# A change to a kernel

A Trainium2 kernel in raw Bass. Each change is traced through the code before it is run; then its result is given, and at the end why.

## The inputs

From the reference program:

~~~python
kernel_name = 'mk_xattn_ffn_d2_seqx_r8_df4a0a'
~~~

The reference program's inputs, by name, type and shape:

~~~text
x: float32 [64, 64, 128]
ctx_768: float32 [64, 64, 96]
mask_BxS_bf1: bool [64, 64]
mask_BxS2_bf1: bool [64, 64]
L0_xattn_Wq: float32 [128, 128]
L0_xattn_Wk: float32 [96, 128]
L0_xattn_Wv: float32 [96, 128]
L0_xattn_W_film_in: float32 [128, 256]
L0_xattn_b_film_in: float32 [256]
L0_xattn_W_film_out: float32 [128, 256]
L0_xattn_b_film_out: float32 [256]
L0_xattn_g_norm_in: float32 [128]
L0_xattn_b_norm_in: float32 [128]
L0_xattn_g_norm_out: float32 [128]
L0_xattn_b_norm_out: float32 [128]
L0_xattn_g_ffn: float32 [128]
L0_xattn_b_ffn: float32 [128]
L0_xattn_W1: float32 [128, 512]
L0_xattn_b1: float32 [512]
L0_xattn_W2: float32 [512, 128]
L0_xattn_b2: float32 [128]
L0_xattn_log_dt: float32 [128]
L0_xattn_A_re: float32 [128, 64]
L0_xattn_A_im: float32 [128, 64]
L0_xattn_C_re: float32 [128, 64]
L0_xattn_C_im: float32 [128, 64]
L0_xattn_D_skip: float32 [128]
L0_xattn_mod_gate: float32 []
L0_ffn_rw1: float32 [128, 512]
L0_ffn_rb1: float32 [512]
L0_ffn_rw2: float32 [512, 8]
L0_ffn_rb2: float32 [8]
L0_ffn_ew1: float32 [8, 128, 512]
L0_ffn_eb1: float32 [8, 512]
L0_ffn_ew2: float32 [8, 512, 128]
L0_ffn_eb2: float32 [8, 128]
L1_xattn_Wq: float32 [128, 128]
L1_xattn_bq: float32 [128]
L1_xattn_Wk: float32 [96, 128]
L1_xattn_bk: float32 [128]
L1_xattn_Wv: float32 [96, 128]
L1_xattn_bv: float32 [128]
L1_xattn_Wo: float32 [128, 128]
L1_xattn_bo: float32 [128]
L1_xattn_scale: float32 [1]
L1_ffn_Wg: float32 [8, 128]
L1_ffn_W1: float32 [8, 256, 128]
L1_ffn_b1: float32 [8, 256]
L1_ffn_A1: float32 [8, 16, 128]
L1_ffn_B1: float32 [8, 256, 16]
L1_ffn_W2: float32 [8, 128, 256]
L1_ffn_b2: float32 [8, 128]
L1_ffn_A2: float32 [8, 16, 256]
L1_ffn_B2: float32 [8, 128, 16]
L1_ffn_W3: float32 [8, 256, 128]
L1_ffn_b3: float32 [8, 256]
L1_ffn_A3: float32 [8, 16, 128]
L1_ffn_B3: float32 [8, 256, 16]
~~~

## The kernel

This version passes the check below. Parts that the changes do not touch are left out, as marked.

~~~python
from contextlib import ExitStack
import numpy as np
import concourse.bass as bass
from concourse import mybir
F32 = mybir.dt.float32
U8 = mybir.dt.uint8
I32 = mybir.dt.int32
U32 = mybir.dt.uint32
F32R = mybir.dt.float32r
ALU = mybir.AluOpType
ACT = mybir.ActivationFunctionType
AX = mybir.AxisListType
P = 128
B, T, D = 64, 64, 128
DC = 96
NT = B * T // P
TB = 4
NBLK = NT // TB
# ... lines 19 to 23 left out
KEPT = 8
KERNEL_AT, ROWS_FROM, ROWS = 11, 16, 5
NS = 64
HID = 512
NE = 8
CAP = 512
HE = 256
R = 16
STILE = 256
NTILE = 2 * B * T // STILE + NE - 1
# ... lines 34 to 39 stand in the diff
TWO_PI = 2.0 * np.pi
ROUND = float(1.5 * 2 ** 23)
VEC = {}
# ... lines 43 to 46 left out
    VEC[_name] = (sum(n for _, n in VEC.values()), _n)
NVEC = sum(n for _, n in VEC.values())
class Steps:
    def __init__(self, eng, sem):
        self.eng, self.sem, self.n = eng, sem, 0
    def did(self, ins):
        ins.then_inc(self.sem, 1)
        self.n += 1
    def wait(self):
        self.eng.wait_ge(self.sem, self.n)
    def then(self, ins):
        self.did(ins)
        self.wait()
# ... lines 60 to 67 left out
class Marks:
    def __init__(self, eng, sem):
        self.eng, self.sem, self.n = eng, sem, 0
    def did(self, ins):
        ins.then_inc(self.sem, 1)
        self.n += 1
        return self.n
    def wait(self, n):
        self.eng.wait_ge(self.sem, n)
class Chip:
    def __init__(self, nc, ctx):
        self.nc, self.ctx = nc, ctx
        self.own, self.before = [], []
    def sb(self, name, shape, dt=F32, ctx=None):
        return (ctx or self.ctx).enter_context(self.nc.sbuf_tensor(name, shape, dt))
    def ps(self, name, shape, ctx, dt=F32):
        return ctx.enter_context(self.nc.psum_tensor(name, shape, dt))
    def sem(self, name):
        self.own.append(self.nc.alloc_semaphore(name=name))
        return self.own[-1]
    def end_phase(self, by=None):
# ... lines 89 to 92 left out
        self.own, self.before = [], self.own
class Tile:
    def __init__(self, t, k, j, fixed):
        self.t, self.k, self.j, self.fixed = t, k, j, fixed
    def by(self, d):
        q = self.j + d
        return Tile(self.t + d, self.k + q // 2, q % 2, self.fixed)
    def real(self):
        return not self.fixed or 0 <= self.t < NT
# ... lines 102 to 112 left out
def after(eng, sem, n):
    if not isinstance(n, int) or n > 0:
        eng.wait_ge(sem, n)
def wide(ap, shape):
    return ap.to_broadcast(shape)
def block_statistics(dve, step, src, w):
    for k in range(TB):
        step.did(dve.bn_stats(w["st"][:, k, :], src[:, k, :]))
    step.wait()
    for k in range(TB):
        m = dve.bn_aggr(w["mv"][:, k, :], w["st"][:, k, :])
    return m
def inverse_root(pool, step, w, done):
    v, r = w["v"][:], w["rstd"][:]
    step.then(pool.tensor_scalar(v, w["mv"][:, :, 1], EPS, None, ALU.add))
    n = v.shape[1]
    pool.tensor_tensor(r, v, w["half"][:, 0:n], ALU.pow).then_inc(done, 1)
def normalise_block(dve, out, src, w):
    for k in range(TB):
        m = dve.tensor_scalar(out[:, k, :], src[:, k, :], w["mv"][:, k, 0:1], w["rstd"][:, k:k + 1], ALU.subtract, ALU.mult)
    return m
class Fold:
# ... lines 135 to 138 left out
        self.A, self.G = A, G
        NC = self.NC
        def sb(name, shape, n):
            return [C.sb(f"fold_{name}{j}", shape, ctx=ctx) for j in range(n)]
# ... lines 143 to 146 left out
        self.done = C.sb("fold_done", [P, 2 * NC * P + NC * D], ctx=ctx)
# ... lines 148 to 150 left out
    def load_factors(self, sp, part):
        A, NC = self.A, self.NC
# ... lines 153 to 164 left out
        j, A = e % self.DEPTH, self.A
# ... lines 166 to 222 left out
        pair = "p (b c) n -> p b c n"
# ... lines 224 to 229 left out
        self.zero = units(112, 1)
# ... lines 231 to 242 left out
    def times(self, step, eng, out, a, b, room, n=1):
        t0, t1 = (room[:, k, 0:n, :] if n > 1 else room[:, k, 0, :] for k in range(2))
# ... lines 245 to 267 left out
def setup(nc, C, A, G):
    K = G.kernel
    with ExitStack() as ctx:
# ... lines 271 to 277 left out
        mv, rstd, shift = G.norm["mv"], G.norm["rstd"], G.norm["shift"]
# ... lines 279 to 284 left out
        with nc.Block() as block:
# ... lines 286 to 316 left out
                step = Steps(pool, s["step"])
# ... lines 318 to 401 left out
            def _(dve):
                step = Steps(dve, s["dve"])
                TT, TS = dve.tensor_tensor, dve.tensor_scalar
# ... lines 405 to 444 left out
def first_attention(nc, C, A, G):
    scale = 1.0 / float(np.sqrt(DH0).astype(np.float32))
    with ExitStack() as ctx:
        def two(name, shape):
            return [C.sb(f"{name}{j}", shape, ctx=ctx) for j in range(2)]
        cs = G.ring
        xf, cf = two("xf", [D, P]), two("cf", [DC, P])
        qt, kb = two("qt", [P, P]), G.at0["kb"]
# ... lines 453 to 458 left out
        pss = [C.ps(f"pss{j}", [P, 512], ctx) for j in range(2)]
# ... lines 460 to 486 left out
        with nc.Block() as block:
# ... lines 488 to 534 left out
                    step.then(pool.tensor_tensor(v, v, norm["mv"][:, q, 1], ALU.mult))
# ... lines 536 to 735 left out
            def _(dve):
# ... lines 737 to 763 left out
                def slot(x):
# ... lines 765 to 789 left out
                    if x.real():
                        done += [replace(x, 0, sc[j], h, found) for h in range(3, H0)]
                        for r in range(1, KTOP // 8):
                            found = top(x, r, wk_[j], done)
                            done = [replace(x, r, wk_[j], h, found) for h in range(H0)]
# ... lines 795 to 802 left out
def convolution(nc, C, A, G):
    CH = 16
    NG = D // CH
    with ExitStack() as ctx:
# ... lines 807 to 810 left out
        with nc.Block() as block:
# ... lines 812 to 833 left out
            def _(pe):
                for g in range(NG):
                    after(pe, s["y_film"], g - 3)
                    for c in range(CH):
                        for b2 in range(2):
                            rows = slice(T * b2, T * b2 + T)
# ... lines 840 to 856 left out
def combine_rows(nc, C, G):
    with ExitStack() as ctx:
# ... lines 859 to 867 stand in the diff
            return slice(b * TB, (b + 1) * TB)
        with nc.Block() as block:
            @block.sync
            def _(sp):
                for b in range(NBLK):
                    for k in range(2):
                        sp.dma_start(ya[:, k, tiles(b), :], planes[:, k, tiles(b), :]).then_inc(fetched[b], 16)
            @block.gpsimd
            def _(pool):
                step = Steps(pool, s["pool"])
                for b in range(NBLK + 1):
                    if b < NBLK:
                        pool.wait_ge(s["scaled"], b + 1)
                        pool.tensor_tensor(ya[:, 0, tiles(b), :], ya[:, 0, tiles(b), :], ya[:, 1, tiles(b), :], ALU.add).then_inc(s["pair"], 1)
# ... lines 882 to 914 stand in the diff
                        for k in range(2):
                            for t in range(b * TB, (b + 1) * TB):
                                m = act.activation(ya[:, k, t, :], ya[:, k, t, :], ACT.Copy, scale=G.prob[:, k, t:t + 1])
                        m.then_inc(s["scaled"], 1)
                    if b >= 3:
                        q = b - 3
                        act.wait_ge(s["turned"], q + 1)
                        act.activation(G.XF[:, q * TB * P:(q + 1) * TB * P], pst[q % 2][:], ACT.Copy).then_inc(s["turned_sb"], 1)
# ... lines 923 to 945 left out
def first_mlp_and_router(nc, C, A, G):
    gv, bv = VEC["L0_xattn_g_ffn"][0], VEC["L0_xattn_b_ffn"][0]
    b1, rb1 = VEC["L0_xattn_b1"][0], VEC["L0_ffn_rb1"][0]
    NH = HID // P
    with ExitStack() as ctx:
        def two(name, shape):
            return [C.sb(f"{name}{j}", shape, ctx=ctx) for j in range(2)]
# ... lines 953 to 955 left out
        xs, xf, xf1 = two("mlp_xs", [P, TB, D]), two("mlp_xf", [D, TB * P]), two("rt_xf", [D, TB * P])
# ... lines 957 to 960 left out
        lg = C.sb("rt_lg", [P, NT, NE], ctx=ctx)
        sel = C.sb("rt_sel", [P, NT, NE], ctx=ctx)
        run = [C.sb(f"rt_run{k}", [P, NT, NE], ctx=ctx) for k in range(2)]
        base = C.sb("rt_base", [P, NE], ctx=ctx)
# ... lines 965 to 976 left out
        row = [m[:].rearrange("p c n -> p (c n)").rearrange("p (i r) -> p i r", r=P) for m in (*hs, *rs)]
        pst = C.ps("mlp_pst", [P, TB * P], ctx)
# ... lines 979 to 987 left out
        var, root = ([C.sem(f"mlp_{n}{q}") for q in range(3)] for n in ("var", "root"))
# ... lines 989 to 991 left out
        def tiles(b):
            return slice(b * TB, (b + 1) * TB)
# ... lines 994 to 1006 left out
        with nc.Block() as block:
# ... lines 1008 to 1151 left out
            def _(dve):
# ... lines 1153 to 1155 left out
                    dve.tensor_tensor(lg[:, tiles(b), :], sums, wide(rb2[:].unsqueeze(1), [P, TB, NE]), ALU.add).then_inc(s["lg"], 1)
# ... lines 1157 to 1193 left out
                TS, TT = dve.tensor_scalar, dve.tensor_tensor
# ... lines 1195 to 1218 left out
                    dve.sem_inc(s["sel"], 1)
# ... lines 1220 to 1262 left out
def first_experts(nc, C, A, G):
    eb1 = VEC["L0_ffn_eb1"][0]
    S = CAP // P
    with ExitStack() as ctx:
        w1, w2 = G.ew1, G.ew2
        AHEAD = 4
# ... lines 1269 to 1274 left out
        pst = C.ps("ex_pst", [P, CAP], ctx)
        psy = [C.ps(f"ex_psy{j}", [P, S, D], ctx) for j in range(2)]
        s = {n: C.sem("ex_" + n) for n in ("turned", "turned_sb", "y", "y_sb", "b2", "later", "zero")}
# ... lines 1278 to 1280 left out
        rows = [C.sem(f"ex_rows_loaded{j}") for j in range(AHEAD)]
        kept = [C.sem(f"ex_kept{j}") for j in range(2)]
        with nc.Block() as block:
            @block.sync
            def _(sp):
                sp.dma_start(b2[:], A["L0_ffn_eb2"].rearrange("(a e) d -> a e d", a=1)).then_inc(s["b2"], 16)
                for e in range(2, NE):
# ... lines 1288 to 1294 stand in the diff
                n13, n2 = 2 * HE, HE // P * D
                kept = G.folded.rearrange("e p w -> p e w")
# ... lines 1297 to 1299 left out
                sp.wait_ge(s["zero"], 1)
                for dst, src in later:
                    sp.dma_start(dst, src).then_inc(s["later"], 16)
                sp.wait_ge(s["later"], 16 * len(later))
            @block.gpsimd
            def _(pool):
                def fetch(e):
                    after(pool, s["turned"], e - AHEAD + 1)
                    for k in range(S):
                        pool.indirect_dma_start(xr[e % AHEAD][:, k, :], None, G.rows,
                                                bass.IndirectOffsetOnAxis(ap=G.source[:, S * e + k:S * e + k + 1], axis=0)
                                                ).then_inc(rows[e % AHEAD], 16)
# ... lines 1312 to 1351 left out
            def _(act):
                act.preload_act_table(ACT.Relu)
                for e in range(NE):
                    after(act, s["y"], e - 1)
                    for c in range(4):
                        act.wait_ge(h_ps[c], e + 1)
                        v = eb1 + 4 * e + c
                        act.activation(hs[e % 2][:, c, :], psh[c][:], ACT.Relu, bias=G.vec[:, v:v + 1]).then_inc(h_sb[c], 1)
            @block.vector
            def _(dve):
# ... lines 1362 to 1366 left out
                dve.memset(G.moe["bd"][:], 0.0).then_inc(s["zero"], 1)
                dve.memset(G.moe["gs"][:], 0.0)
                for e in range(NE):
                    dve.wait_ge(s["turned"], e + 1)
                    dve.tensor_copy(xt[e % 2][:], pst[:]).then_inc(s["turned_sb"], 1)
                    if e > 0:
# ... lines 1373 to 1389 stand in the diff
        ones = C.sb("a1_ones", [P, 2, 2, 2, DH1], ctx=ctx)
        vb = two("vb", [P, 2 * NP * 32])
        qt, kr, kb = two("qt", [P, P]), two("kr", [P, P]), two("kb", [P, 2, HG, T])
# ... lines 1393 to 1399 stand in the diff
            ("m0", []), ("m1", []), ("d", []), ("q", []), ("sel", [NE]), ("pos", [NE]))}
        gate = C.sb("r2_gate", [P, 2, NT], ctx=ctx)
        oh, prod = C.sb("r2_oh", [P, NBLK, 2, TB, NE], ctx=ctx), C.sb("r2_prod", [P, NBLK, 2, TB, NE], ctx=ctx)
# ... lines 1403 to 1410 left out
        exp_of, exp_at = (C.sb("r2_" + n, [P, NTILE], ctx=ctx) for n in ("of", "at"))
        gt = C.sb("r2_gt", [P, NBLK, P], ctx=ctx)
        psx = C.ps("a1_psx", [P, 512], ctx)
# ... lines 1414 to 1427 stand in the diff
            whole = vb[j][:]
            return bass.AP(whole.tensor, whole.offset + T * odd * whole.ap[0][0] + DH1 * odd,
                           [[whole.ap[0][0], T], [64, NP], [48, 2], [1, DH1]])
        def tiles(b):
            return slice(b * TB, (b + 1) * TB)
        def part(b):
            return {k: m[:, tiles(b)] for k, m in full.items()} | {"half": G.half}
        def due(x, lag):
            b, rest = divmod(x.t - lag - (TB - 1), TB)
            return b if rest == 0 and 0 <= b < NBLK else None
# ... lines 1438 to 1444 stand in the diff
            return max(0, min(NBLK, (x.t - 1 - lag - (TB - 1)) // TB + 1))
        LG, SEL, PLACE = 4, 5, 6
        LAST = NBLK - 1
        with nc.Block() as block:
            @block.gpsimd
            def _(pool):
                step = Steps(pool, s["pool"])
                step.then(pool.memset(m4[:], 1.0))
                for g in range(4):
                    rows = m4[32 * g:32 * g + 32, :]
                    step.then(pool.affine_select(out=rows, in_=rows, compare_op=ALU.is_ge, fill=0.0,
                                                 base=0, pattern=[[-DH1, HG]], channel_multiplier=1))
                    step.then(pool.affine_select(out=rows, in_=rows, compare_op=ALU.is_ge, fill=0.0,
                                                 base=DH1 - 1, pattern=[[DH1, HG]], channel_multiplier=-1))
                pool.sem_inc(s["zero"], 1)
# ... lines 1460 to 1465 left out
                pool.sem_inc(s["zero"], 1)
                pool.iota(home_i[:], pattern=[[B * T, 2], [1, NT]], base=0, channel_multiplier=NT).then_inc(r["iota"], 1)
                pool.iota(tile_i[:], pattern=[[1, NTILE]], base=0, channel_multiplier=0).then_inc(r["iota"], 1)
                pool.wait_ge(s["ready"], 1)
                def root(b):
                    w = part(b)
                    pool.wait_ge(r["var"], b + 1)
                    step.did(pool.tensor_scalar(w["v"], w["mv"][:, :, 1], EPS, None, ALU.add))
# ... lines 1474 to 1479 stand in the diff
                        pool.wait_ge(s["k_sb"], a.t + 1)
                        after(pool, s["scores"], 2 * (a.t - 1))
                        k = kr[a.j][:].rearrange("p (b k) -> p b k", b=2)
                        for h in range(HG):
                            m = pool.tensor_scalar(kb[a.j][:, :, h, :], k, m4[:, h:h + 1], bk4[:, h:h + 1], ALU.mult, ALU.add)
                            if h < HG - 1:
# ... lines 1486 to 1491 stand in the diff
                    if 0 <= b < NBLK:
                        if t == 0:
                            pool.wait_ge(r["rows"], b + 1)
# ... lines 1495 to 1503 left out
                for b in (LAST - 1, LAST):
                    pool.wait_ge(r["rows"], b + 1)
                    pool.wait_ge(r["slot"], b + 1)
                    for t in range(TB):
                        if b < LAST and t == 2:
                            root(LAST)
                        send(b, t)
                for j in range(NB):
# ... lines 1512 to 1523 stand in the diff
                        after(pe, s["centred"], 2 * g.t)
                        for half in range(2):
                            for b in range(2):
                                for h in range(2):
                                    rows = slice(64 * half + 32 * h, 64 * half + 32 * h + 32)
# ... lines 1529 to 1538 stand in the diff
                            mm = pe.matmul(psx[:, P:2 * P], wk[:], G.ctxT[:, tok], start=True, stop=True)
                        if g.real():
                            heads = wv[:].rearrange("c (k o d) -> c o k d", o=2, d=DH1)
                            for b in range(2):
                                for odd in range(2):
# ... lines 1544 to 1563 stand in the diff
                        after(pe, s["x"], d.t)
                        project(d)
                    if x.real():
                        turn(x)
# ... lines 1568 to 1575 stand in the diff
                            for i in range(4):
                                k = 2 * i + odd
# ... lines 1578 to 1594 stand in the diff
                    pe.matmul(out, G.triu[:], full["sel"][:, tiles(b)].rearrange("p k e -> p (k e)"), start=True, stop=False)
                    pe.matmul(out, G.ones[:], run[:, tiles(b), :].rearrange("p k e -> p (k e)"),
                              start=False, stop=True).then_inc(r["ranks"], 1)
# ... lines 1598 to 1605 stand in the diff
                        after(pe, s["turned_sb"], 2 * x.t + half - 1)
                        for k in range(4):
# ... lines 1608 to 1643 stand in the diff
                    after(pe, r["gt"], half)
                    for k in range(4):
# ... lines 1646 to 1648 left out
                    for b in range(4 * half, 4 * half + 4):
                        pe.wait_ge(s["x"], NT)
                        pe.wait_ge(r["pos"], LAST)
                        after(pe, r["bias_sum"], b - 3)
                        pe.matmul(pss[b // 2 % 2][:, b % 2, :], gt[:, b, :], bd[:].rearrange("p k d -> p (k d)"),
                                  start=True, stop=True).then_inc(r["bias"], 1)
# ... lines 1655 to 1662 stand in the diff
                ident = ACT.Identity
                def exp(g, half):
                    if g.real():
# ... lines 1666 to 1668 left out
                        act.activation(pp[g.j][:, h, :], dd[g.j][:, h, :], ACT.Exp).then_inc(s["exp"], 1)
                def keep_rows(b, k):
                    t = b * TB + k
# ... lines 1672 to 1689 stand in the diff
                            v = psx[T * odd:T * odd + T, 256:384].rearrange("p (k c d) -> p k c d", c=2, d=DH1)
                            m = act.activation(vb_rows(g.j, odd), v, ACT.Copy)
                        m.then_inc(s["v_sb"], 1)
# ... lines 1693 to 1695 left out
                    if due(x, LG) is not None:
                        b = due(x, LG)
                        act.wait_ge(r["root"], b + 1)
# ... lines 1699 to 1708 left out
                def keep_places(b):
                    h = rb[b % NB][:, :, :, D:D + 1].bitcast(U32).rearrange("p k t a -> p k (t a)")
                    act.activation(h, home_i[:, :, tiles(b)], ACT.Copy).then_inc(r["rows"], 1)
                def keep_turned(x):
                    after(act, s["o"], x.t - 1)
# ... lines 1714 to 1730 stand in the diff
                    keep_rows(b, 0)
                    keep_rows(b, 1)
                    second_gate(b)
# ... lines 1734 to 1743 stand in the diff
            @block.vector
            def _(dve):
                step = Steps(dve, r["dve"])
                TS, TT = dve.tensor_scalar, dve.tensor_tensor
                shape = [P, TB, NE]
                iota = wide(G.iota8[:].unsqueeze(1), shape)
                dve.wait_ge(s["zero"], 1)
                TS(bqs[:], G.vec[:, bqi:bqi + 1], sca[:, 0:1], None, ALU.mult)
                TS(bk4[:], m4[:], G.vec[:, bki:bki + 1], None, ALU.mult).then_inc(s["ready"], 1)
                dve.memset(run[:, 0, :], 0.0)
# ... lines 1754 to 1762 stand in the diff
                    w = part(b)
                    lg, e, m, idx = w["lg"], w["e"], w[f"m{k}"], w["idx"]
# ... lines 1765 to 1772 left out
                    step.then(dve.scalar_tensor_tensor(w["lg"], oh[:, b, 0, :, :], TAKEN, w["lg"], ALU.mult, ALU.add))
# ... lines 1774 to 1785 left out
                def place_ranks(b):
                    ranks = rank_place(b).rearrange("p (k e) -> p k e", e=NE)
# ... lines 1788 to 1821 left out
                def slot_of(x):
# ... lines 1823 to 1857 left out
                    if due(x, LG) is not None:
                        dve.wait_ge(r["lg"], due(x, LG) + 1)
# ... lines 1860 to 1864 left out
                def statistics(n):
                    dve.wait_ge(s["x"], n.t + 1)
                    step.did(dve.bn_stats(full["st"][:, n.t, :], G.X[:, n.t, :]))
                def normalise(c):
# ... lines 1869 to 1875 stand in the diff
                    dve.wait_ge(r["var"], b + 1)
                    w = part(b)
                    step.did(TT(w["mc"], across(w["mv"][:, :, 0]), wide(cols[:].unsqueeze(1), shape), ALU.mult))
# ... lines 1879 to 1889 stand in the diff
                    p0, p1 = (wide(gate[:, k, tq].rearrange("p (b t) -> p b t", t=TB).unsqueeze(3), [P, 4, TB, NE]) for k in range(2))
                    step.did(TT(gx[0][:, q], oh[:, q, 0], p0, ALU.mult))
                    step.then(TT(gx[1][:, q], oh[:, q, 1], p1, ALU.mult))
                    TT(gs[:, q, :, 0:NE], gx[0][:, q], gx[1][:, q], ALU.add).then_inc(r["gs"], 1)
                march(slot_of, -1, NT - 1)
                t0, t1, t2, t3 = (Tile(t, t // 2, t % 2, True) for t in range(NT - 4, NT))
                centre_logits(LAST - 1)
                dve.wait_ge(r["lg"], LAST)
# ... lines 1898 to 1912 left out
                m.then_inc(r["var"], 1)
                means(LAST)
                centre_logits(LAST)
                dve.wait_ge(r["lg"], LAST + 1)
# ... lines 1917 to 1920 left out
                gates(0)
                gates(1)
# ... lines 1923 to 1930 stand in the diff
    NX, NW, NY = 12, 8, 6
    WF = 2 * HE + NC * D + 4
    with ExitStack() as ctx:
        def some(n, name, shape, dt=F32):
# ... lines 1935 to 1942 left out
        pst = [C.ps(f"e1_pst{j}", [P, STILE], ctx) for j in range(2)]
        s = {n: C.sem("e1_" + n) for n in ("y", "y_sb", "turned", "x_high", "x_low", "w_high", "w_low", "away")}
# ... lines 1945 to 1947 left out
        rows, weights, kept = ([C.sem(f"e1_{n}{j}") for j in range(k)] for n, k in (("rows", NX), ("weights", NW), ("kept", NY)))
        def w13(i):
            return wf[i % NW][:, 0:2 * HE].rearrange("d (m c p) -> d m c p", m=2, c=NC)
        with nc.Block() as block:
            @block.sync
            def _(sp):
                for i in range(NTILE):
                    e = sp.value_load(G.tiles[0:1, 0, i:i + 1], min_val=0, max_val=NE - 1)
                    row = sp.value_load(G.tiles[0:1, 1, i:i + 1], min_val=0, max_val=SROWS - STILE)
# ... lines 1957 to 2054 left out
def combine_pairs(nc, C, G):
    with ExitStack() as ctx:
# ... lines 2057 to 2060 left out
        def tiles(b):
            return slice(b * TB, (b + 1) * TB)
        with nc.Block() as block:
            @block.sync
            def _(sp):
# ... lines 2066 to 2072 left out
                sp.wait_ge(s["stored"], NBLK * 16)
            @block.vector
            def _(dve):
                for b in range(NBLK):
                    x = G.X[:, tiles(b), :]
                    dve.wait_ge(fetched[b], 2 * 16)
                    dve.tensor_tensor(x, x, ya[:, 0, tiles(b), :], ALU.add).then_inc(s["one"], 1)
                    dve.wait_ge(s["one"], b + 1)
                    dve.tensor_tensor(x, x, ya[:, 1, tiles(b), :], ALU.add).then_inc(s["both"], 1)
class Globals:
    pass
def program(nc, A, out, last=99):
    with ExitStack() as ctx:
        C, G = Chip(nc, ctx), Globals()
        G.kd = nc.dram_tensor("s4d_kernel", (D, P), F32, kind="Internal").ap()
        G.rows = nc.dram_tensor("rows", (B * T, D), F32, kind="Internal").ap()
        G.planes = nc.dram_tensor("planes", (1 + 2 * B * T + NE * CAP, D), F32, kind="Internal").ap()
        G.slots = nc.dram_tensor("expert_slots", (SROWS, ROW), F32, kind="Internal").ap()
# ... lines 2091 to 2097 stand in the diff
        G.triu = C.sb("triu", [P, P])
        G.ones = C.sb("ones", [P, P])
        G.onesrow = C.sb("onesrow", [1, P])
        G.iota8 = C.sb("iota8", [P, NE])
        G.vec = C.sb("vec", [P, NVEC])
        G.tmask = C.sb("tmask", [P, NT])
        G.mg = C.sb("mg", [P, 1])
        G.dt = C.sb("dt", [P, 1])
        G.rstd2 = C.sb("rstd2", [P, NT])
        G.half = C.sb("minus_half", [P, NT])
        G.mlp = {n: C.sb("mlp_" + n, k) for n, k in (("w1", [D, HID]), ("rw1", [D, HID]), ("w2", [P, HID // P, D]),
                 ("rw2", [P, HID // P, 32]), ("b2", [P, D]), ("gout", [P, D]), ("bout", [P, D]), ("rb2", [P, NE]))}
# ... lines 2110 to 2115 left out
            G.wq = C.sb("wq", [P, P], ctx=early)
            G.wk = C.sb("wk", [DC, P], ctx=early)
            G.wv = C.sb("wv", [DC, D], ctx=early)
# ... lines 2119 to 2136 left out
        with ExitStack() as late:
            G.XF = C.sb("XF", [D, B * T], ctx=late)
# ... lines 2139 to 2141 left out
            G.ew2 = [C.sb(f"ew2{j}", [P, 4, D], ctx=late) for j in range(2)]
            if last >= 3:
# ... lines 2144 to 2152 stand in the diff
                C.end_phase(nc.gpsimd)
            if last >= 7:
# ... lines 2155 to 2177 left out
~~~

## The check

Each version is built for the chip and then run in the instruction-level simulator with its race detector on. The run must end, and the outputs must be finite and agree with the reference within bounds. A version can fail by a data race, a semaphore race, a deadlock, NaN or inf, wrong values, a read of memory that it has not written, or a refusal by the build. The simulator fills memory that was never written with NaN and refuses most reads of bytes that still belong to an earlier tile.

## Change 1, to the kernel above

~~~diff
--- before.py
+++ after.py
@@ -34,6 +34,7 @@
 SROWS = (NE - 1) * B * T + NTILE * STILE
 SPARE = 2 * B * T
 ROW = D + 2
+DE = D + NE
 EPS = 1e-5
 MASKED = -1e30
 TAKEN = -3e38
@@ -859,9 +860,17 @@
         ya = C.sb("comb_y", [P, 2, NT, D], ctx=ctx)
         xs = [C.sb(f"comb_xs{j}", [P, TB, D], ctx=ctx) for j in range(2)]
         ln = [{n: C.sb(f"comb_{n}{j}", [P, TB] + k, ctx=ctx) for n, k in (("st", [6]), ("mv", [2]), ("v", []), ("rstd", []))} | {"half": G.half}
-              for j in range(2)]
+              for j in range(4)]
         pst = [C.ps(f"comb_pst{j}", [P, TB * P], ctx) for j in range(2)]
-        s = {n: C.sem("comb_" + n) for n in ("scaled", "pair", "sum", "var", "root", "xs", "turned", "turned_sb", "dve", "pool")}
+        std = [C.sb(f"comb_std{j}", [P, TB], ctx=ctx) for j in range(4)]
+        mc, sl = (C.sb("comb_" + n, [P, TB, NE], ctx=ctx) for n in ("mc", "sl"))
+        wot, cstt = (C.sb("comb_" + n, [P, P], ctx=ctx) for n in ("wot", "cstt"))
+        psc, psd = (C.ps("comb_" + n, [P, 512], ctx) for n in ("psc", "psd"))
+        psl = [C.ps(f"comb_psl{j}", [P, TB * NE], ctx) for j in range(2)]
+        wo, wg, wgt, cst, cols = G.att["wo"], *(G.moe[n] for n in ("wg", "wgt", "cst", "cols"))
+        bvi = VEC["L1_xattn_bv"][0]
+        s = {n: C.sem("comb_" + n) for n in ("scaled", "pair", "sum", "var", "root", "xs", "turned", "turned_sb", "dve", "pool",
+                                             "opened", "wgt", "rows_of", "cst", "cst_turned", "extra", "logits", "base")}
         fetched = [C.sem(f"comb_fetched{b}") for b in range(NBLK)]
         planes = G.planes[1:1 + 2 * B * T, :].rearrange("(k p t) d -> p k t d", k=2, p=P)
         def tiles(b):
@@ -882,33 +891,77 @@
                     if b > 0:
                         pool.wait_ge(s["var"], b)
                         after(pool, s["xs"], b - 2)
-                        inverse_root(pool, step, ln[(b - 1) % 2], s["root"])
+                        w = ln[(b - 1) % 4]
+                        step.then(pool.tensor_scalar(w["v"][:], w["mv"][:, :, 1], EPS, None, ALU.add))
+                        step.then(pool.tensor_tensor(w["rstd"][:], w["v"][:], w["half"][:, 0:TB], ALU.pow))
+                        after(pool, s["base"], b - 4)
+                        pool.tensor_tensor(std[(b - 1) % 4][:], w["v"][:], w["rstd"][:], ALU.mult).then_inc(s["root"], 1)
             @block.vector
             def _(dve):
                 step = Steps(dve, s["dve"])
-                for b in range(NBLK + 1):
+                def base(q):
+                    w = ln[q % 4]
+                    shape = [P, TB, NE]
+                    dve.wait_ge(s["logits"], q + 1)
+                    step.did(dve.tensor_tensor(sl[:], psl[q % 2][:].rearrange("p (k e) -> p k e", e=NE), wide(std[q % 4][:].unsqueeze(2), shape), ALU.mult))
+                    step.then(dve.tensor_tensor(mc[:], wide(w["mv"][:, :, 0].unsqueeze(2), shape), wide(cols[:].unsqueeze(1), shape), ALU.mult))
+                    dve.tensor_tensor(G.XE[:, tiles(q), D:DE], sl[:], mc[:], ALU.add).then_inc(s["base"], 1)
+                    dve.wait_ge(s["base"], q + 1)
+                dve.wait_ge(s["rows_of"], 1)
+                dve.tensor_tensor(cst[:, 0:D], G.att["bo"][:], psd[:, 0:D], ALU.add).then_inc(s["cst"], 1)
+                for b in range(NBLK + 4):
                     if b < NBLK:
                         x = G.X[:, tiles(b), :]
                         dve.wait_ge(s["pair"], b + 1)
                         dve.tensor_tensor(x, x, ya[:, 0, tiles(b), :], ALU.add).then_inc(s["sum"], 1)
                         dve.wait_ge(s["sum"], b + 1)
                         after(dve, s["xs"], b - 1)
-                        block_statistics(dve, step, x, ln[b % 2]).then_inc(s["var"], 1)
-                    if b > 0:
+                    if b >= 4:
+                        base(b - 4)
+                    if b < NBLK:
+                        block_statistics(dve, step, x, ln[b % 4]).then_inc(s["var"], 1)
+                    if 0 < b <= NBLK:
                         q = b - 1
                         dve.wait_ge(s["root"], q + 1)
                         after(dve, s["turned"], q - 1)
-                        normalise_block(dve, xs[q % 2], G.X[:, tiles(q), :], ln[q % 2]).then_inc(s["xs"], 1)
+                        normalise_block(dve, xs[q % 2], G.X[:, tiles(q), :], ln[q % 4]).then_inc(s["xs"], 1)
             @block.tensor
             def _(pe):
-                for b in range(NBLK):
-                    pe.wait_ge(s["xs"], b + 1)
-                    after(pe, s["turned_sb"], b - 1)
-                    for k in range(TB):
-                        mm = pe.transpose(pst[b % 2][:, k * P:(k + 1) * P], xs[b % 2][:, k, :], G.ident[:])
-                    mm.then_inc(s["turned"], 1)
+                pe.matmul(psd[:, 0:D], wide(G.vec[:, bvi:bvi + 1], [P, P]), wo[:, 0:D], start=True, stop=True).then_inc(s["rows_of"], 1)
+                pe.transpose(psc[:, 128:128 + NE], wg[:], G.ident[0:NE, 0:NE])
+                pe.transpose(psc[:, 256:384], wo[:, 0:D], G.ident[:]).then_inc(s["opened"], 1)
+                pe.wait_ge(s["cst"], 1)
+                pe.transpose(psd[:, 0:P], cst[:, 0:D], G.ident[:]).then_inc(s["opened"], 1)
+                pe.wait_ge(s["cst_turned"], 1)
+                pe.matmul(psc[:, 0:NE], G.ones[:], wgt[:], start=True, stop=True)
+                pe.matmul(psc[:, 32:32 + NE], wot[:], wgt[:], start=True, stop=True)
+                pe.matmul(psc[:, 64:64 + NE], cstt[:], wgt[:], start=True, stop=True).then_inc(s["opened"], 1)
+                for b in range(NBLK + 2):
+                    if b < NBLK:
+                        pe.wait_ge(s["xs"], b + 1)
+                        after(pe, s["turned_sb"], b - 1)
+                        for k in range(TB):
+                            mm = pe.transpose(pst[b % 2][:, k * P:(k + 1) * P], xs[b % 2][:, k, :], G.ident[:])
+                        mm.then_inc(s["turned"], 1)
+                    if b > 1:
+                        q = b - 2
+                        pe.wait_ge(s["turned_sb"], q + 1)
+                        after(pe, s["base"], q - 1)
+                        for k in range(TB):
+                            t = q * TB + k
+                            mm = pe.matmul(psl[q % 2][:, k * NE:(k + 1) * NE], G.XF[:, t * P:(t + 1) * P], wgt[:], start=True, stop=True)
+                        mm.then_inc(s["logits"], 1)
             @block.scalar
             def _(act):
+                act.wait_ge(s["opened"], 1)
+                act.activation(wgt[:], psc[:, 128:128 + NE], ACT.Copy)
+                act.activation(wot[:], psc[:, 256:384], ACT.Copy)
+                act.wait_ge(s["opened"], 2)
+                act.activation(cstt[:], psd[:, 0:P], ACT.Copy).then_inc(s["cst_turned"], 1)
+                act.wait_ge(s["opened"], 3)
+                act.activation(cols[:], psc[:, 0:NE], ACT.Copy)
+                act.activation(wo[:, D:DE], psc[:, 32:32 + NE], ACT.Copy)
+                act.activation(cst[:, D:DE], psc[:, 64:64 + NE], ACT.Copy).then_inc(s["extra"], 1)
                 for b in range(NBLK + 3):
                     if b < NBLK:
                         act.wait_ge(fetched[b], 2 * 16)
@@ -1288,7 +1341,7 @@
                     sp.wait_ge(s["y"], e - 1)
                     expert_weights(sp, A, G, e, loaded[e % 2])
                 m = G.att
-                later = [(m["w" + k][:], A["L1_xattn_W" + k]) for k in "qkvo"]
+                later = [(m["w" + k][:, 0:D], A["L1_xattn_W" + k]) for k in "qkvo"]
                 later += [(m["bo"][:], A["L1_xattn_bo"].partition_broadcast(P)), (m["scale"][:], A["L1_xattn_scale"].partition_broadcast(P))]
                 later += [(G.moe["wg"][:], A["L1_ffn_Wg"])]
                 later += [(G.moe["bd"][32 * k:32 * k + NE, k, :], A["L1_ffn_b2"]) for k in range(TB)]
@@ -1373,17 +1426,15 @@
                         keep_rows(e - 1)
                 keep_rows(NE - 1)
 def second_attention_and_router(nc, C, A, G):
-    bqi, bki, bvi = (VEC["L1_xattn_" + n][0] for n in ("bq", "bk", "bv"))
+    bqi, bki = (VEC["L1_xattn_" + n][0] for n in ("bq", "bk"))
     HG = 4
     NP = H1 // 2
     NB = 3
     with ExitStack() as ctx:
         def two(name, shape, dt=F32):
             return [C.sb(f"a1_{name}{j}", shape, dt, ctx=ctx) for j in range(2)]
-        wq, wk, wv, wo, bo, sca = (G.att[n] for n in ("wq", "wk", "wv", "wo", "bo", "scale"))
-        gs, bd, wg, wgt = (G.moe[n] for n in ("gs", "bd", "wg", "wgt"))
-        cst = C.sb("a1_const", [P, D], ctx=ctx)
-        cols = C.sb("r2_cols", [P, NE], ctx=ctx)
+        wq, wk, wv, wo, sca = (G.att[n] for n in ("wq", "wk", "wv", "wo", "scale"))
+        gs, bd, cst, cols = (G.moe[n] for n in ("gs", "bd", "cst", "cols"))
         bqs = C.sb("a1_bqs", [P, 1], ctx=ctx)
         m4 = C.sb("a1_m4", [P, HG], ctx=ctx)
         bk4 = C.sb("a1_bk4", [P, HG], ctx=ctx)
@@ -1393,7 +1444,6 @@
         mx, dd, pp = two("mx", [P, H1]), two("dd", [P, H1, T]), two("pp", [P, H1, T])
         pt = two("pt", [P, NP, P])
         rt, of = two("rt", [P, P]), two("of", [P, P])
-        xf = two("xf", [D, P])
         rb = [C.sb(f"r2_rows{j}", [P, 2, TB, ROW], ctx=ctx) for j in range(NB)]
         full = {n: C.sb("r2_" + n, [P, NT] + k, ctx=ctx) for n, k in (
             ("st", [6]), ("mv", [2]), ("v", []), ("nm", []), ("rstd", []), ("shift", []), ("mc", [NE]), ("lg", [NE]), ("e", [NE]), ("idx", []),
@@ -1414,14 +1464,13 @@
         pss = [C.ps(f"a1_pss{h}", [P, 2, 512], ctx) for h in range(2)]
         psp = [C.ps(f"a1_psp{h}", [P, 4, P], ctx) for h in range(2)]
         pso = C.ps("a1_pso", [P, 512], ctx)
-        psl = pso[:, 384:384 + TB * NE]
-        psr = pso[:, 384 + TB * NE:384 + 2 * TB * NE]
+        psr = pso[:, 448:448 + TB * NE]
         psn = psx[:, 0:NE]
         s = {n: C.sem("a1_" + n) for n in (
-            "ready", "const_ps", "const", "zero", "qkv", "v_sb", "q_sb", "k_sb", "kb",
+            "ready", "zero", "qkv", "based", "v_sb", "q_sb", "k_sb", "kb",
             "scores", "max", "centred", "exp", "turned", "turned_sb", "inverse", "o", "of", "y", "x", "pool")}
         r = {n: C.sem("r2_" + n) for n in (
-            "iota", "wg_ps", "wgt", "xf", "logits", "lg", "var", "root", "rows", "d", "exp", "sel", "ranks", "pos", "counted",
+            "iota", "lg", "var", "root", "rows", "d", "exp", "sel", "ranks", "pos", "counted",
             "slot", "gs", "gturned", "gt", "bias", "bias_sum", "dve")}
         sent = [C.sem(f"r2_sent{j}") for j in range(NB)]
         def vb_rows(j, odd):
@@ -1438,7 +1487,7 @@
         def outcome(t):
             return pss[1][:, 0, :] if t == NT - 1 else pso
         def result(t):
-            return {NT - 3: pss[0][:, 0, P:2 * P], NT - 2: pss[0][:, 1, P:2 * P], NT - 1: pss[0][:, 0, P:2 * P]}.get(t, pso[:, P:2 * P])
+            return {NT - 3: pss[0][:, 0, 0:DE], NT - 2: pss[0][:, 1, 0:DE], NT - 1: pss[0][:, 0, 0:DE]}.get(t, pso[:, 2 * P:2 * P + DE])
         def rank_place(b):
             return {LAST - 1: pss[1][:, 1, 0:TB * NE], LAST: psp[0][:, 0, 0:TB * NE]}.get(b, psr)
         def done(x, lag):
@@ -1474,6 +1523,9 @@
                     step.then(pool.tensor_scalar(w["nm"], w["mv"][:, :, 0], -1.0, None, ALU.mult))
                     step.then(pool.tensor_tensor(w["rstd"], w["v"], w["half"][:, 0:TB], ALU.pow))
                     pool.tensor_tensor(w["shift"], w["nm"], w["rstd"], ALU.mult).then_inc(r["root"], 1)
+                def add_constant(g):
+                    row = G.XE[:, g.t, :]
+                    pool.tensor_tensor(row, row, cst[:], ALU.add).then_inc(s["based"], 1)
                 def slot_of(x):
                     a = x.by(3)
                     if a.real():
@@ -1486,6 +1538,8 @@
                                 step.then(m)
                         m.then_inc(s["kb"], 1)
                         pool.wait_ge(s["kb"], a.t + 1)
+                    if x.by(1).real():
+                        add_constant(x.by(1))
                     if due(x, 3) is not None:
                         root(due(x, 3))
                     b, t = divmod(x.t - PLACE - (TB - 1), TB)
@@ -1512,12 +1566,8 @@
                     pool.wait_ge(sent[j], 2 * TB * 16 * len(range(j, NBLK, NB)))
             @block.tensor
             def _(pe):
-                pe.transpose(psx[:, 384:384 + NE], wg[:], G.ident[0:NE, 0:NE]).then_inc(r["wg_ps"], 1)
-                pe.matmul(pso[:, 384:512], wide(G.vec[:, bvi:bvi + 1], [P, P]), wo[:], start=True, stop=True)
-                pe.wait_ge(r["wgt"], 1)
-                pe.matmul(pso[:, 0:NE], G.ones[:], wgt[:], start=True, stop=True).then_inc(s["const_ps"], 1)
                 def slot_of(x):
-                    a, g, c, d, n, l = x.by(3), x.by(1), x.by(-1), x.by(-2), x.by(-3), x.by(-4)
+                    a, g, c, d = x.by(3), x.by(1), x.by(-1), x.by(-2)
                     if g.real():
                         pe.wait_ge(s["q_sb"], g.t + 1)
                         pe.wait_ge(s["kb"], g.t + 1)
@@ -1529,10 +1579,9 @@
                                     mm = pe.matmul(pss[half][T * b:T * b + T, h, 0:HG * T], qt[g.j][rows, T * b:T * b + T],
                                                    kb[g.j][rows, b, :, :], start=True, stop=True)
                             mm.then_inc(s["scores"], 1)
-                    if a.real() or g.real() or n.real():
+                    if a.real() or g.real():
                         after(pe, s["q_sb"], min(a.t, NT))
                         after(pe, s["v_sb"], min(g.t, NT))
-                        after(pe, r["xf"], n.t)
                         if a.real():
                             tok = slice(a.t * P, a.t * P + P)
                             mm = pe.matmul(psx[:, 0:P], wq[:], G.XF[:, tok], start=True, stop=True)
@@ -1544,20 +1593,14 @@
                                     mm = pe.matmul(psx[T * odd:T * odd + T, 256 + T * b:256 + T * b + T],
                                                    G.ctxT[:, g.t * P + T * b:g.t * P + T * b + T], heads[:, odd],
                                                    start=True, stop=True)
-                        if n.real():
-                            pe.wait_ge(s["x"], n.t + 1)
-                            mm = pe.transpose(psx[:, 384:512], G.X[:, n.t, :], G.ident[:])
                         mm.then_inc(s["qkv"], 1)
                     ranked = due(x, PLACE)
-                    if c.real() or l.real() or ranked is not None:
+                    if c.real() or ranked is not None:
                         after(pe, s["of"], min(c.t, NT))
                         after(pe, s["x"], min(c.t - 1, NT))
-                        after(pe, r["lg"], done(x, LG))
                         after(pe, r["pos"], done(x, PLACE))
                     if c.real():
                         attend(c)
-                    if l.real():
-                        logits(l)
                     if ranked is not None:
                         ranks(ranked)
                     if d.real():
@@ -1568,8 +1611,6 @@
                 def attend(c):
                     pe.wait_ge(s["turned_sb"], 2 * c.t + 2)
                     pe.wait_ge(s["v_sb"], c.t + 1)
-                    if c.t == 0:
-                        pe.wait_ge(s["const"], 1)
                     out = outcome(c.t)
                     for b in range(2):
                         for odd in range(2):
@@ -1578,17 +1619,11 @@
                                 mm = pe.matmul(out[32 * i:32 * i + 32, T * b:T * b + T],
                                                vb[c.j][:, 32 * (NP * b + k):32 * (NP * b + k) + 32],
                                                pt[c.j][:, k, T * b:T * b + T], start=odd == 0, stop=odd == 1)
-                    for b in range(2):
-                        for odd in range(2):
-                            for i in range(4):
-                                mm = pe.matmul(out[32 * i:32 * i + 32, 256 + T * b:256 + T * b + T],
-                                               ones[:, odd].rearrange("p s o d -> p (s o d)"),
-                                               pt[c.j][:, 2 * i + odd, T * b:T * b + T], start=odd == 0, stop=odd == 1)
+                    for odd in range(2):
+                        for i in range(4):
+                            mm = pe.matmul(out[32 * i:32 * i + 32, P:2 * P], ones[:, odd].rearrange("p s o d -> p (s o d)"),
+                                           pt[c.j][:, 2 * i + odd, :], start=odd == 0, stop=odd == 1)
                     mm.then_inc(s["o"], 1)
-                def logits(l):
-                    pe.wait_ge(r["xf"], l.t + 1)
-                    k = l.t % TB
-                    pe.matmul(psl[:, k * NE:(k + 1) * NE], xf[l.j][:], wgt[:], start=True, stop=True).then_inc(r["logits"], 1)
                 def ranks(b):
                     pe.wait_ge(r["sel"], b + 1)
                     out = rank_place(b)
@@ -1598,8 +1633,7 @@
                 def project(d):
                     pe.wait_ge(s["of"], d.t + 1)
                     out = result(d.t)
-                    pe.matmul(out, G.onesrow[:], cst[0:1, :], start=True, stop=False)
-                    pe.matmul(out, of[d.j][:], wo[:], start=False, stop=True).then_inc(s["y"], 1)
+                    pe.matmul(out, of[d.j][:], wo[:], start=True, stop=True).then_inc(s["y"], 1)
                 def turn(x):
                     for half in range(2):
                         pe.wait_ge(s["exp"], 2 * x.t + half + 1)
@@ -1608,36 +1642,22 @@
                             h = 8 * half + 2 * k
                             mm = pe.transpose(psp[half][:, k, :], pp[x.j][:, h:h + 2, :].rearrange("p h k -> p (h k)"), G.ident[:])
                         mm.then_inc(s["turned"], 1)
-                def turn_row(n):
-                    pe.wait_ge(s["x"], n.t + 1)
-                    after(pe, r["xf"], n.t)
-                    pe.transpose(psx[:, 384:512], G.X[:, n.t, :], G.ident[:]).then_inc(s["qkv"], 1)
                 march(slot_of, -3, NT - 1)
                 t0, t1, t2, t3 = (Tile(t, t // 2, t % 2, True) for t in range(NT - 4, NT))
                 turn(t3)
-                pe.wait_ge(s["x"], t0.t + 1)
-                logits(t0.by(-1))
-                pe.wait_ge(s["v_sb"], NT)
-                turn_row(t0)
                 pe.wait_ge(s["centred"], 2 * NT)
                 project(t1)
-                pe.wait_ge(r["lg"], LAST)
+                pe.wait_ge(s["x"], t0.t + 1)
                 attend(t2)
                 attend(t3)
                 ranks(LAST - 1)
-                turn_row(t1)
                 project(t2)
-                pe.wait_ge(s["of"], t2.t + 1)
-                logits(t0)
-                logits(t1)
-                turn_row(t2)
                 pe.wait_ge(s["x"], t1.t + 1)
                 project(t3)
-                logits(t2)
-                turn_row(t3)
-                logits(t3)
                 pe.wait_ge(s["turned_sb"], 2 * NT)
                 ranks(LAST)
+                pe.wait_ge(s["q_sb"], NT)
+                pe.wait_ge(s["v_sb"], NT)
                 pe.matmul(psn, G.ones[:], run[:, NT, :], start=True, stop=True).then_inc(r["counted"], 1)
                 for half in range(2):
                     pe.wait_ge(r["gs"], half + 1)
@@ -1655,8 +1675,6 @@
             @block.scalar
             def _(act):
                 act.preload_act_table(ACT.Exp)
-                act.wait_ge(r["wg_ps"], 1)
-                act.activation(wgt[:], psx[:, 384:384 + NE], ACT.Copy).then_inc(r["wgt"], 1)
                 act.wait_ge(s["ready"], 1)
                 act.wait_ge(s["zero"], 2)
                 act.wait_ge(r["iota"], 2)
@@ -1672,18 +1690,15 @@
                     act.activation(rb[b % NB][:, :, k, 0:D], wide(G.X[:, t:t + 1, :], [P, 2, D]), ident,
                                    scale=full["rstd"][:, t:t + 1], bias=full["shift"][:, t:t + 1])
                 def slot_of(x):
-                    a, g, n = x.by(3), x.by(1), x.by(-3)
+                    a, g = x.by(3), x.by(1)
                     exp(g, 0)
-                    if a.real() or g.real() or n.real():
+                    if a.real() or g.real():
                         act.wait_ge(s["qkv"], x.t + 4)
                     if a.real():
                         after(act, s["scores"], 2 * (a.t - 1))
                         after(act, s["kb"], a.t - 1)
                         act.activation(kr[a.j][:], psx[:, P:2 * P], ACT.Copy).then_inc(s["k_sb"], 1)
                         act.activation(qt[a.j][:], psx[:, 0:P], ident, scale=sca[:, 0:1], bias=bqs[:, 0:1]).then_inc(s["q_sb"], 1)
-                    if n.real():
-                        after(act, r["logits"], n.t - 1)
-                        act.activation(xf[n.j][:], psx[:, 384:512], ACT.Copy).then_inc(r["xf"], 1)
                     if g.real():
                         after(act, s["o"], g.t - 1)
                         for odd in range(2):
@@ -1714,17 +1729,12 @@
                     for half in range(2):
                         act.wait_ge(s["turned"], 2 * x.t + half + 1)
                         act.activation(pt[x.j][:, 4 * half:4 * half + 4, :], psp[half][:], ACT.Copy).then_inc(s["turned_sb"], 1)
-                def keep_row(n):
-                    act.wait_ge(s["qkv"], n.t + 7)
-                    after(act, r["logits"], n.t - 1)
-                    act.activation(xf[n.j][:], psx[:, 384:512], ACT.Copy).then_inc(r["xf"], 1)
                 def second_gate(b):
                     act.wait_ge(r["d"], b + 1)
                     act.activation(part(b)["d"], part(b)["d"], ACT.Exp).then_inc(r["exp"], 1)
                 march(slot_of, -3, NT - 1)
                 t0, t1, t2, t3 = (Tile(t, t // 2, t % 2, True) for t in range(NT - 4, NT))
                 keep_turned(t3)
-                keep_row(t0)
                 for b in (LAST - 1, LAST):
                     act.wait_ge(r["root"], b + 1)
                     after(act, sent[b % NB], 2 * TB * 16 * (b // NB))
@@ -1734,10 +1744,6 @@
                     keep_rows(b, 2)
                     keep_rows(b, 3)
                     keep_places(b)
-                    if b < LAST:
-                        keep_row(t1)
-                        keep_row(t2)
-                        keep_row(t3)
                 for half in range(2):
                     act.wait_ge(r["gturned"], half + 1)
                     act.activation(gt[:, 4 * half:4 * half + 4, :], psp[1][:], ACT.Copy).then_inc(r["gt"], 1)
@@ -1754,9 +1760,6 @@
                 step.did(TS(first[:], G.iota8[:], float(B * T), float(NE * B * T), ALU.mult, ALU.add))
                 dve.wait_ge(r["iota"], 2)
                 step.then(dve.tensor_copy(tile_f[:], tile_i[:]))
-                dve.wait_ge(s["const_ps"], 1)
-                dve.tensor_copy(cols[:], pso[:, 0:NE])
-                TT(cst[:], bo[:], pso[:, 384:512], ALU.add).then_inc(s["const"], 1)
                 def across(ap):
                     return wide(ap.unsqueeze(2), shape)
                 def largest(b, k):
@@ -1869,7 +1872,7 @@
                     out = outcome(c.t)
                     dve.wait_ge(s["o"], c.t + 1)
                     after(dve, s["y"], min(c.t, NT - 2))
-                    dve.reciprocal(rt[c.j][:], out[:, 2 * P:3 * P]).then_inc(s["inverse"], 1)
+                    dve.reciprocal(rt[c.j][:], out[:, P:2 * P]).then_inc(s["inverse"], 1)
                     dve.wait_ge(s["inverse"], c.t + 1)
                     TT(of[c.j][:], out[:, 0:P], rt[c.j][:], ALU.mult).then_inc(s["of"], 1)
                 def means(b):
@@ -1879,11 +1882,12 @@
                 def centre_logits(b):
                     w = part(b)
                     step.wait()
-                    dve.wait_ge(r["logits"], (b + 1) * TB)
-                    TT(w["lg"], psl.rearrange("p (k e) -> p k e", e=NE), w["mc"], ALU.subtract).then_inc(r["lg"], 1)
+                    dve.wait_ge(s["x"], (b + 1) * TB)
+                    TT(w["lg"], G.XE[:, tiles(b), D:DE], w["mc"], ALU.subtract).then_inc(r["lg"], 1)
                 def add_result(d):
-                    row = G.X[:, d.t, :]
+                    row = G.XE[:, d.t, :]
                     dve.wait_ge(s["y"], d.t + 1)
+                    dve.wait_ge(s["based"], d.t + 1)
                     TT(row, row, result(d.t), ALU.add).then_inc(s["x"], 1)
                 def gates(half):
                     q, tq = slice(4 * half, 4 * half + 4), slice(4 * half * TB, 4 * (half + 1) * TB)
@@ -1923,8 +1927,8 @@
                 table()
                 for b in range(NBLK):
                     dve.wait_ge(r["bias"], b + 1)
-                    rows = G.X[:, tiles(b), :].rearrange("p k d -> p (k d)")
-                    TT(rows, rows, pss[b // 2 % 2][:, b % 2, :], ALU.add).then_inc(r["bias_sum"], 1)
+                    rows = G.X[:, tiles(b), :]
+                    TT(rows, rows, pss[b // 2 % 2][:, b % 2, :].rearrange("p (k d) -> p k d", d=D), ALU.add).then_inc(r["bias_sum"], 1)
 def second_experts(nc, C, A, G):
     NC = HE // P
     S = STILE // P
@@ -2091,7 +2095,8 @@
         G.folded = nc.dram_tensor("folded_weights", (NE, P, 2 * HE + HE // P * D + 4), F32, kind="Internal").ap()
         G.pair = nc.dram_tensor("expert_pairs", (SPARE + NTILE * STILE, D), F32, kind="Internal").ap()
         G.out = out
-        G.X = C.sb("X", [P, NT, D])
+        G.XE = C.sb("X", [P, NT, DE])
+        G.X = G.XE[:, :, 0:D]
         G.XT = C.sb("XT", [P, NT, D])
         G.ctxT = C.sb("ctxT", [DC, B * T])
         G.ident = C.sb("ident", [P, P])
@@ -2144,9 +2149,10 @@
                 first_mlp_and_router(nc, C, A, G)
                 C.end_phase()
             tail = late.enter_context(ExitStack())
-            G.att = {n: C.sb("a1_" + n, k, ctx=tail) for n, k in (("wq", [D, D]), ("wk", [DC, D]), ("wv", [DC, D]), ("wo", [D, D]),
+            G.att = {n: C.sb("a1_" + n, k, ctx=tail) for n, k in (("wq", [D, D]), ("wk", [DC, D]), ("wv", [DC, D]), ("wo", [D, DE]),
                      ("bo", [P, D]), ("scale", [P, 1]))}
-            G.moe = {n: C.sb("e1_" + n, k, ctx=tail) for n, k in (("bd", [P, TB, D]), ("gs", [P, NBLK, TB, 32]), ("wg", [NE, D]), ("wgt", [D, NE]))}
+            G.moe = {n: C.sb("e1_" + n, k, ctx=tail) for n, k in (("bd", [P, TB, D]), ("gs", [P, NBLK, TB, 32]), ("wg", [NE, D]), ("wgt", [D, NE]),
+                     ("cst", [P, DE]), ("cols", [P, NE]))}
             G.tiles = C.sb("tile_table", [P, 2, NTILE], I32, ctx=tail)
             if last >= 6:
                 first_experts(nc, C, A, G)
~~~

### Trace

1. The diff in order.
   - `DE = 136` is new.
   - `combine_rows` gets four `ln` sets, four `std`, `mc`, `sl`, `wot`, `cstt`, PSUM `psc`, `psd`, `psl[2]`, and eight semaphores. Pool also makes `std`. DVE gets `base(q)` and the constant. PE and ACT get a prologue, and PE gets `logits`.
   - `first_experts` loads `[:, 0:D]`.
   - `second_attention_and_router` drops `xf`, `psl`, the row transposes, `logits` and the constant matmul. `result` moves to `pso[:, 256:392]` and `psr` to 448:480. Pool gains `add_constant`, and `attend` puts its sums at P:2P.
   - `G.X` becomes a view of `G.XE`. `wo` widens, and `cst`, `cols` move to `G.moe`.

2. Prologue of `combine_rows`: is every handoff ordered? PE writes `psd` and incs `rows_of`. DVE waits 1, reads `psd`, writes `cst[:, 0:D]`, incs `cst`. PE meanwhile transposes into `psc` (opened 1). It then waits `cst`, so DVE has left `psd`, and transposes into `psd` (opened 2). ACT waits 1 and reads `psc`, waits 2 and reads `psd`, incs `cst_turned`. PE writes `psc[:, 0:8]`, 32:40 and 64:72 only after that wait. The ACT queue is strict FIFO, so its earlier `psc` reads precede the increment. ACT waits 3 and makes `cols`, `wo[:, D:DE]`, `cst[:, D:DE]`. No bank has two engines at once.

3. Values of the prologue. `wot[k,m] = wo[m,k]`, so `psc[:, 32:40]` is `wo @ Wg`. Likewise 64:72 is `cst @ Wg`, on every partition the same row. `cols` is the column sum of Wg. `wg` is [8,128], its transpose [128,8] fits `wgt`. The identity slice is 8 by 8. Every size is legal.

4. Does DVE read `cols` without waiting on `extra`? `base(q)` waits `logits` q+1. PE raises that after `turned_sb` q+1, which ACT raises after the `cols` write in its FIFO. The chain orders it. `wo` and `cst` tails are read only in the next phase.

5. Main loop, by hand (NBLK = 8).
   - DVE b=0: sum and statistics 0. b=1: statistics 1, then root 1, xs 0.
   - PE b=2 waits xs 3, transposes, then does logits 0 after `turned_sb` 1. ACT gives that at its b=3.
   - DVE b=4: `base(0)` waits logits 1. PE b=2 needs xs(2), issued at DVE b=3, so no cycle.
   - DVE b=7: `base(3)` needs logits(3) from PE b=5, which needs xs(5), DVE b=6.
   - Tail: DVE b=8 does base(4) and xs(7). b=11 does base(7), from PE b=9.
   - Pool b=8 waits `base` 4, given at DVE b=7.
   All counts are met.

6. Reuse of the four sets. Statistics b write `ln[b % 4]`; `base(b-4)` ran just before and waited on its own `base`. Pool rewrites `std[(b-1)%4]` after base b-4, that is base(b-5), the previous user. `rstd` of that slot was last read by xs(b-5), covered by `xs` b-2. `sl` and `mc` are protected by the closing `dve.wait_ge(s["base"], q + 1)`.

7. `psl`: PE writes slot q%2 after `base` ≥ q-1, so base(q-2) has read it. PE may write `psl[1]` while DVE reads `psl[0]`. Each is 128 bytes; if the two shared a bank this would be a collision. Whether `psum_tensor` starts each tensor in its own bank is not printed, and the Trainium skill does not say. The passing code double-buffers `e1_pst` at 1 KiB, but the lines that use it are left out. This stays open as a risk, not a finding.

8. Meaning of `base`: XF holds (x-mean)*rstd; times std = (v+eps)*rstd, plus mean*cols, gives X@Wg. The destination `G.XE[:, tiles(q), D:DE]` is disjoint from X's columns. Correct.

9. `add_constant(g)`: x from -1 to 30 gives g 0..31 if Pool's march covers them; `root(6)` falls at x=30 by `due(x, 3)`, consistent with that. `add_result(d)` waits `based` d+1 and `y` d+1. DVE slot x needs Pool slot x-2, and Pool adds the constant before its `root` and `send` waits. A cycle would require Pool slot y to wait, ahead of `add_constant`, for DVE slot y+3 or later. There it only waits `k_sb` and `scores` 2(y+2), which PE gives in slot y. No cycle.

10. `qkv` count: a or g is real for every x from -3 to 30, so each slot raises it once, and ACT's `x.t + 4` matches. PE's waits on `q_sb` and `v_sb` still fence `psx`, which in the slots is read only by ACT. At the end `q_sb` NT and `v_sb` NT precede `psn`.

11. `pso` bank. `attend(c)` waits of ≥ c, x ≥ c-1 and pos. `project(c-1)` follows while DVE might read out(c); `after(dve, s["y"], min(c.t, NT - 2))` holds DVE until that projection has finished. Columns 0:256, 256:392 and 448:480 are disjoint. Removing the `lg` wait is right, as DVE now takes logits from SBUF. The `ranks` reader's place in DVE's slot is left out and unchanged.

12. Sums: `ones[:, odd]` has M = 4*8 = 32 and does not depend on b, so one N=128 matmul replaces two. Within a quadrant, the odd=0 start is followed by odd=1 with no other start between, so `has_written` serves. The reciprocal reads P:2P, matching.

13. Removed `const` wait: does `attend(0)` still see `ones` and `vb` ready? ACT waits `zero` 2 before all its work, and PE waits `v_sb`. Ordered.

14. Tail of PE: `project(t1)` follows centred 2*NT, so `pss[0][:, 0, :]` is free. `attend(t2)` waits x ≥ t0+1 and follows `project(t1)`, which waited of(t1). `project(t2)` uses the other bank; `project(t3)` waits x ≥ t1+1. `ranks(LAST-1)` keeps its position before `project(t2)`. `centre_logits(LAST)` waits x ≥ 32, after the last additions that `var` needs.

15. View `G.X`: the printed merge of (k d) was rewritten as three dimensions; no other printed use merges. Left-out uses cannot be judged. SBUF grows by about 3 KiB in `combine_rows`; the total cannot be formed. PSUM there is at most six banks.

16. Weighing: no printed line leads to a fault. The riskiest new access is the pair of additions to one XE row by Pool and DVE, closed by `dve.wait_ge(s["based"], d.t + 1)`. What remains is the placement of `psl` and the unseen lines. A pass is expected.

Verdict before the run: it passes the check (chance of passing: 77 in 100).

### Result

The version passed the check. It also gave the right result on a Trainium2 chip.

## Why change 1 passed

A near version failed with a data race:

~~~text
PsumBankConflict: PSUM bank conflict (core 0): DVE READ(comb_psc) and the earlier PE WRITE(comb_psc) both use PSUM bank 2, partitions 0-31, and nothing orders them: the earlier instruction is PE instruction #1270 and engine DVE is only synchronized with PE instructions through #1268.
Prior Instruction I-8709 :  PE Matmult out=[dt.float32@comb_psc_set+256:[[512, 128], [1, 128]]] in=[dt.float32@ident_set:[[128, 128], [1, 128]], dt.float32@a1_wo_set:[[136, 128], [1, 128]]] start_tensor_calc=True stop_tensor_calc=True is_transpose=True tile_size=(128, 128) tile_position=(0, 0)  update:S[comb_opened]++1
[cut]
~~~

From that version to this one (the hunks that bear on the fault; one other is left out):

~~~diff
--- before.py
+++ after.py
@@ -861,10 +861,10 @@
         xs = [C.sb(f"comb_xs{j}", [P, TB, D], ctx=ctx) for j in range(2)]
         ln = [{n: C.sb(f"comb_{n}{j}", [P, TB] + k, ctx=ctx) for n, k in (("st", [6]), ("mv", [2]), ("v", []), ("rstd", []))} | {"half": G.half}
-              for j in range(2)]
+              for j in range(4)]
         pst = [C.ps(f"comb_pst{j}", [P, TB * P], ctx) for j in range(2)]
-        std = [C.sb(f"comb_std{j}", [P, TB], ctx=ctx) for j in range(2)]
+        std = [C.sb(f"comb_std{j}", [P, TB], ctx=ctx) for j in range(4)]
         mc, sl = (C.sb("comb_" + n, [P, TB, NE], ctx=ctx) for n in ("mc", "sl"))
         wot, cstt = (C.sb("comb_" + n, [P, P], ctx=ctx) for n in ("wot", "cstt"))
-        psc = C.ps("comb_psc", [P, 512], ctx)
+        psc, psd = (C.ps("comb_" + n, [P, 512], ctx) for n in ("psc", "psd"))
         psl = [C.ps(f"comb_psl{j}", [P, TB * NE], ctx) for j in range(2)]
         wo, wg, wgt, cst, cols = G.att["wo"], *(G.moe[n] for n in ("wg", "wgt", "cst", "cols"))
@@ -892,23 +892,23 @@
                         pool.wait_ge(s["var"], b)
                         after(pool, s["xs"], b - 2)
-                        w = ln[(b - 1) % 2]
+                        w = ln[(b - 1) % 4]
                         step.then(pool.tensor_scalar(w["v"][:], w["mv"][:, :, 1], EPS, None, ALU.add))
                         step.then(pool.tensor_tensor(w["rstd"][:], w["v"][:], w["half"][:, 0:TB], ALU.pow))
-                        after(pool, s["base"], b - 2)
-                        pool.tensor_tensor(std[(b - 1) % 2][:], w["v"][:], w["rstd"][:], ALU.mult).then_inc(s["root"], 1)
+                        after(pool, s["base"], b - 4)
+                        pool.tensor_tensor(std[(b - 1) % 4][:], w["v"][:], w["rstd"][:], ALU.mult).then_inc(s["root"], 1)
             @block.vector
             def _(dve):
                 step = Steps(dve, s["dve"])
                 def base(q):
-                    w = ln[q % 2]
+                    w = ln[q % 4]
                     shape = [P, TB, NE]
                     dve.wait_ge(s["logits"], q + 1)
-                    step.did(dve.tensor_tensor(sl[:], psl[q % 2][:].rearrange("p (k e) -> p k e", e=NE), wide(std[q % 2][:].unsqueeze(2), shape), ALU.mult))
+                    step.did(dve.tensor_tensor(sl[:], psl[q % 2][:].rearrange("p (k e) -> p k e", e=NE), wide(std[q % 4][:].unsqueeze(2), shape), ALU.mult))
                     step.then(dve.tensor_tensor(mc[:], wide(w["mv"][:, :, 0].unsqueeze(2), shape), wide(cols[:].unsqueeze(1), shape), ALU.mult))
                     dve.tensor_tensor(G.XE[:, tiles(q), D:DE], sl[:], mc[:], ALU.add).then_inc(s["base"], 1)
                     dve.wait_ge(s["base"], q + 1)
                 dve.wait_ge(s["rows_of"], 1)
-                dve.tensor_tensor(cst[:, 0:D], G.att["bo"][:], psc[:, 0:D], ALU.add).then_inc(s["cst"], 1)
-                for b in range(NBLK + 2):
+                dve.tensor_tensor(cst[:, 0:D], G.att["bo"][:], psd[:, 0:D], ALU.add).then_inc(s["cst"], 1)
+                for b in range(NBLK + 4):
                     if b < NBLK:
                         x = G.X[:, tiles(b), :]
@@ -917,26 +917,25 @@
                         dve.wait_ge(s["sum"], b + 1)
                         after(dve, s["xs"], b - 1)
-                        if b >= 2:
-                            base(b - 2)
-                        block_statistics(dve, step, x, ln[b % 2]).then_inc(s["var"], 1)
-                    if b >= NBLK:
-                        base(b - 2)
+                    if b >= 4:
+                        base(b - 4)
+                    if b < NBLK:
+                        block_statistics(dve, step, x, ln[b % 4]).then_inc(s["var"], 1)
                     if 0 < b <= NBLK:
                         q = b - 1
                         dve.wait_ge(s["root"], q + 1)
                         after(dve, s["turned"], q - 1)
-                        normalise_block(dve, xs[q % 2], G.X[:, tiles(q), :], ln[q % 2]).then_inc(s["xs"], 1)
+                        normalise_block(dve, xs[q % 2], G.X[:, tiles(q), :], ln[q % 4]).then_inc(s["xs"], 1)
             @block.tensor
             def _(pe):
-                pe.matmul(psc[:, 0:D], wide(G.vec[:, bvi:bvi + 1], [P, P]), wo[:, 0:D], start=True, stop=True).then_inc(s["rows_of"], 1)
+                pe.matmul(psd[:, 0:D], wide(G.vec[:, bvi:bvi + 1], [P, P]), wo[:, 0:D], start=True, stop=True).then_inc(s["rows_of"], 1)
                 pe.transpose(psc[:, 128:128 + NE], wg[:], G.ident[0:NE, 0:NE])
                 pe.transpose(psc[:, 256:384], wo[:, 0:D], G.ident[:]).then_inc(s["opened"], 1)
                 pe.wait_ge(s["cst"], 1)
-                pe.transpose(psc[:, 384:512], cst[:, 0:D], G.ident[:]).then_inc(s["opened"], 1)
+                pe.transpose(psd[:, 0:P], cst[:, 0:D], G.ident[:]).then_inc(s["opened"], 1)
                 pe.wait_ge(s["cst_turned"], 1)
                 pe.matmul(psc[:, 0:NE], G.ones[:], wgt[:], start=True, stop=True)
                 pe.matmul(psc[:, 32:32 + NE], wot[:], wgt[:], start=True, stop=True)
                 pe.matmul(psc[:, 64:64 + NE], cstt[:], wgt[:], start=True, stop=True).then_inc(s["opened"], 1)
-                for b in range(NBLK + 1):
+                for b in range(NBLK + 2):
                     if b < NBLK:
                         pe.wait_ge(s["xs"], b + 1)
@@ -945,7 +944,7 @@
                             mm = pe.transpose(pst[b % 2][:, k * P:(k + 1) * P], xs[b % 2][:, k, :], G.ident[:])
                         mm.then_inc(s["turned"], 1)
-                    if b > 0:
-                        q = b - 1
-                        pe.wait_ge(s["turned_sb"], b)
+                    if b > 1:
+                        q = b - 2
+                        pe.wait_ge(s["turned_sb"], q + 1)
                         after(pe, s["base"], q - 1)
                         for k in range(TB):
~~~

The place most easily broken is the opening of `combine_rows`. PE runs `pe.matmul(psd[:, 0:D], ...)` with the `rows_of` increment, then two transposes into `psc` with no wait between. DVE waits only for `rows_of`, then reads the product, so its read may overlap those transposes.

The near version put the product in `psc[:, 0:D]`. Its message names DVE READ(comb_psc) against PE instruction #1270, the transpose at `comb_psc_set+256`, with DVE synchronized only through #1268, likely the `rows_of` matmul. The columns differ, 0:128 and 256:384, but bank 2 and partitions 0-31 are shared.

`psc, psd = (C.ps("comb_" + n, [P, 512], ctx) ...)` gives the product its own tensor of 512 fp32, the size of a whole bank. PE returns to `psd` only after `pe.wait_ge(s["cst"], 1)`, when DVE's read is done. ACT reads `psd` after `opened` 2, and PE rewrites `psc` after `cst_turned`.

The deciding rule is in the PSUM skill page and the message alike: two engines on one bank and quadrant need an order, whatever the columns. The page says the chip raises an error and does not arbitrate. The near version on a chip: not run.

The trace in hindsight. The forecast was right. Step 2 decided it: "PE meanwhile transposes into `psc`" while DVE reads `psd`.

Step 9, "There it only waits `k_sb` and `scores`", is false: `pool.wait_ge(s["kb"], a.t + 1)` also precedes `add_constant`, though Pool raises `kb` itself. Its "Pool slot x-2" rests on left-out DVE lines; `add_constant(d)` runs in Pool slot d-1. By that "x-2", a wait ahead of `add_constant` for DVE slot y+2 could already close a cycle, so "DVE slot y+3 or later" is false too.

Step 3, "`cols` is the column sum of Wg", is false by its own [8,128] shape: `cols` sums each row over 128 columns. Its `wo @ Wg` and `cst @ Wg`, and the X@Wg of step 8, are false in the same way: each product is with `wgt`, the transpose.

Step 7's doubt about `psl` banks is settled for this build by the pass. Steps 9, 11 and 13 lean on left-out lines. Step 16 ranked the XE row as riskiest, not `psd`.

To carry over. When a prologue packs several small PE products into one PSUM bank, check whether PE, after the increment that releases a reader, goes on writing that bank and quadrant; disjoint columns do not help.
